# A change to a kernel

A Trainium2 kernel in raw Bass. Each change is traced through the code before it is run; then its result is given, and at the end why.

## The inputs

From the reference program:

~~~python
kernel_name = 'mk_conv_preact_d2_conv_nchw512_8159a9'
_drawn_inputs = setup_inputs
def setup_inputs(seed: int = 0):
    np.random.seed(seed)
    _w = jnp.asarray
    def _rec_inputs():
        import jax
        import jax.numpy as jnp
        _gk = jax.random.key(seed)
        x = -0.0005207 + 1.001 * jax.random.normal(jax.random.fold_in(_gk, 1), (1, 512, 64, 64), jnp.float32)
        return x
    x = _rec_inputs()
    def _L0_conv_setup():
        import jax, jax.numpy as jnp
        import numpy as np
        HEADS = 8
        def _conv1x1(x, w, gain):
            return jnp.einsum('bcxy,oc->boxy', x, w * gain)
        key = jax.random.key(seed)
        ks = jax.random.split(key, 5)
        B, C, H, W = (1, 512, 64, 64)
        dim_inner = 512
        fmap = jax.random.normal(ks[0], (B, C, H, W), jnp.float32)
        wq = jax.random.normal(ks[1], (dim_inner, C), jnp.float32)
        wk = jax.random.normal(ks[2], (dim_inner, C), jnp.float32)
        wv = jax.random.normal(ks[3], (dim_inner, C), jnp.float32)
        wo = jax.random.normal(ks[4], (C, dim_inner), jnp.float32)
        return {'fmap': fmap, 'wq': wq, 'wk': wk, 'wv': wv, 'wo': wo}
    _L0_conv_all = _L0_conv_setup()
    _L0_conv_in = {k: v for k, v in _L0_conv_all.items() if k in ('wq', 'wk', 'wv', 'wo', )}
    del _L0_conv_all
    def _L1_conv_setup():
        import jax, jax.numpy as jnp
        import numpy as np
        SCOPE = 63
        IN_CHANNELS = 512
        DAMP = 0.12
        STD = 8.0
        def _mexican_hat(scope, damping, std):
            x = jnp.arange(scope, dtype=jnp.float32) - (scope - 1) / 2.0
            norm = damping * (2.0 / (jnp.sqrt(3.0 * std) * np.pi ** 0.25))
            k = norm * (1.0 - (x / std) ** 2) * jnp.exp(-x ** 2 / (2.0 * std ** 2))
            return k[None, None, :]
        def _pad_roll(k, in_channels, scope):
            pad_left = (in_channels - scope) // 2
            pad_right = in_channels - scope - pad_left
            padded = jnp.concatenate([jnp.zeros((pad_left,), k.dtype), k, jnp.zeros((pad_right,), k.dtype)])
            return jnp.roll(padded, in_channels // 2 + 1)
        key = jax.random.key(seed)
        activations = jax.random.normal(key, (32, IN_CHANNELS, 56, 56), dtype=jnp.float32)
        inhibition_filter = _mexican_hat(SCOPE, DAMP, STD)
        return {'activations': activations, 'inhibition_filter': inhibition_filter}
    _L1_conv_all = _L1_conv_setup()
    _L1_conv_in = {k: v for k, v in _L1_conv_all.items() if k in ('inhibition_filter', )}
    del _L1_conv_all
    return {
        "x": x,
        "L0_conv_wq": _L0_conv_in["wq"],
        "L0_conv_wk": _L0_conv_in["wk"],
        "L0_conv_wv": _L0_conv_in["wv"],
        "L0_conv_wo": _L0_conv_in["wo"],
        "L1_conv_inhibition_filter": _L1_conv_in["inhibition_filter"],
    }
def setup_inputs(seed=0):
    import zlib
    import numpy as np
    out = dict(_drawn_inputs(seed))
    spreads = {}
    factors = {}
    for name, (base, spread) in spreads.items():
        noise = np.random.default_rng([zlib.crc32(name.encode()), seed]).standard_normal(out[name].shape)
        drawn = base * np.exp(spread * noise) if base else spread * noise
        out[name] = jnp.asarray(drawn.astype(out[name].dtype))
    for name, factor in factors.items():
        out[name] = (out[name] * factor).astype(out[name].dtype)
    return out
~~~

## The kernel

This version passes the check below. Parts that the changes do not touch are left out, as marked.

~~~python
from contextlib import ExitStack
import concourse.bass as bass
from concourse import mybir
F32 = mybir.dt.float32
F32R = mybir.dt.float32r
ALU = mybir.AluOpType
ACT = mybir.ActivationFunctionType
AX = mybir.AxisListType
C = 512
N = 4096
HEADS = 8
D = C // HEADS
P = 128
CT = C // P
CONVOLUTION_ORDER = (1, 2, 3, 0)
CH = 512
NCH = N // CH
GAIN = float(C) ** -0.5
SCOPE = 63
GN_EPS = 1e-5
TILES = (HEADS // 2) * NCH
JT = N // P
UNITS = 2 * (CH // P) * NCH
STEP = 4
STEPS = JT // STEP
UNITS_OF_STEPS = (8, 8, 8, 9, 9, 9, 9, 4)
PSLOTS = 8
POOL_SLOTS = (1, 2, 3, 5, 6, 7)
DVE_JTS = [j for j in range(JT) if j % PSLOTS not in POOL_SLOTS]
POOL_JTS = [j for j in range(JT) if j % PSLOTS in POOL_SLOTS]
DVE_OPS = len(DVE_JTS) - 1
POOL_OPS = len(POOL_JTS) - 1
KM_DMAS, KAB_DMAS, QM_DMAS, QAB_DMAS = 4, 7, 2, 6
def wait(engine, semaphore, count):
    if not isinstance(count, int) or count > 0:
        engine.wait_ge(semaphore, count)
def group_statistics(nc, sem, stats, mv, ex, psum, gmat, root, mean, rstd, ready):
    step = sem("gn_step")
    sums = sem("gn_sums")
    rooted = sem("gn_root")
    def vector(dve):
# ... lines 42 to 51 left out
        dve.wait_ge(step, CT + 4)
        nc.vector.tensor_tensor(ex[:, :, 1], psum[:, :, 1], ex[:, :, 0], ALU.subtract).then_inc(step, 1)
        dve.wait_ge(step, CT + 5)
        nc.vector.tensor_scalar(root[:, :, 0], ex[:, :, 1], GN_EPS, None, ALU.add).then_inc(step, 1)
# ... lines 56 to 65 left out
        dve.wait_ge(ready, 1)
    def tensor(pe):
        pe.wait_ge(step, CT + 2)
        nc.tensor.matmul(psum[:, :, :].rearrange("p m s -> p (m s)"), gmat[:, :],
                         mv[:, :, :].rearrange("p m s -> p (m s)"), start=True, stop=True).then_inc(sums, 1)
    def scalar(act):
        act.wait_ge(step, CT + 6)
        nc.scalar.activation(root[:, :, 1], root[:, :, 0], ACT.Sqrt).then_inc(rooted, 1)
    return vector, tensor, scalar
def projections(nc, x, wq_t, wk_t, wv_t, gmat_d, sel_d, q_s, k_s, v_s, aa_s):
    with ExitStack() as ctx:
        def sb(name, shape, dt=F32):
            return ctx.enter_context(nc.sbuf_tensor(name, shape, dt))
        def sem(name):
            return ctx.enter_context(nc.semaphore(name))
# ... lines 81 to 102 left out
        acc = ctx.enter_context(nc.psum_tensor("p1_acc", [P, 4, CH], F32))
        aa_ps = ctx.enter_context(nc.psum_tensor("p1_aa", [P, CH], F32))
        gn_ps = ctx.enter_context(nc.psum_tensor("p1_gn", [P, CT, 2], F32))
        x_loaded = [[sem(f"p1_x_loaded{m}{half}") for half in "ab"] for m in range(CT)]
        consts_loaded = sem("p1_consts_loaded")
# ... lines 108 to 131 left out
        block = ctx.enter_context(nc.Block())
        weights = (wq_t, wk_t, wv_t)
        raw = (w_raw[:, 0, :, :], w_raw[:, 1, :, :], v_and_sq[:, :, :])
        def wait_bank(pe, n, p):
            m, kind = divmod((p - 4) % 12, 3)
            before = n if p >= 4 else n - 1
            if kind == 2:
                wait(pe, v_done, 4 * before + m + 1)
            else:
                wait(pe, qk_lo_done, 8 * before + 2 * m + kind + 1)
        @block.sync
        def _(sp):
            sp.dma_start(gmat[:, :], gmat_d).then_inc(consts_loaded, 16)
            sp.dma_start(sel_raw[:, :, :], sel_d).then_inc(consts_loaded, 16)
            for m in range(CT):
                for half in range(2):
                    cols = slice(half * N // 2, (half + 1) * N // 2)
                    sp.dma_start(x_sb[:, m, cols], x[m * P:(m + 1) * P, cols]).then_inc(x_loaded[m][half], 16)
            for w in range(3):
                sp.dma_start(raw[w], weights[w].rearrange("(c p) o -> p c o", p=P)).then_inc(w_loaded[w], 16)
            def store(k, slot):
                n = 2 * k + slot
                for m in range(CT):
                    for kind, dst in enumerate((q_s, k_s)):
                        sp.wait_ge(qk_lo_done, 8 * n + 2 * m + kind + 1)
                        for h in range(2):
                            sp.dma_start(dst[2 * m + h, :, :, bass.ts(n, CH)].rearrange("s c n -> c s n"),
                                         qk_st[h * D:(h + 1) * D, kind, :, :].bitcast(F32)
                                         ).then_inc(qk_stored[kind], 16)
                    sp.wait_ge(v_done, 4 * n + m + 1)
                    sp.dma_start(v_s[:, :, 4 * n + m, :].rearrange("q p d -> p q d"),
                                 v_st[:, m % 2, :].rearrange("p (q d) -> p q d", q=CT)
                                 ).then_inc(v_stored[m % 2], 16)
                sp.wait_ge(aa_lo_done, n + 1)
                sp.dma_start(aa_s[:, :, bass.ts(n, CH)], aa_st[:, slot, :, :].bitcast(F32)).then_inc(aa_stored[slot], 16)
            with sp.Fori(0, NCH // 2, 1) as k:
                store(k, 0)
                store(k, 1)
            for s in range(2):
                sp.wait_ge(qk_stored[s], 32 * CT * NCH)
                sp.wait_ge(v_stored[s], 16 * CT * NCH // 2)
                sp.wait_ge(aa_stored[s], 16 * NCH // 2)
        @block.scalar
        def _(act):
            act.wait_ge(consts_loaded, 32)
            nc.scalar.copy(sel[:, :, :], sel_raw[:, :, :]).then_inc(sel_done, 1)
            def weight_hi(w):
                act.wait_ge(w_loaded[w], 16)
                nc.scalar.copy(w_hi[:, w, :, :], raw[w]).then_inc(w_hi_done, 1)
            def normalised_hi(n, slot):
                wait(act, qk_ready, 8 * (n - 1))
                wait(act, v_ready, 4 * (n - 1))
                for m in range(CT):
                    act.wait_ge(xn_done, CT * n + m + 1)
                    nc.scalar.copy(xn_hi[:, slot, m, :], xn[:, m, :]).then_inc(xn_hi_done, 1)
            def evacuate(k, slot, prepare=True):
                n = 2 * k + slot
                for m in range(CT):
                    for kind in range(2):
                        p = 3 * m + kind
                        act.wait_ge(qk_ready, 8 * n + 2 * m + kind + 1)
                        wait(act, qk_stored[kind], 32 * (4 * n + m))
                        nc.scalar.mul(qk_st[:, kind, 0, :], acc[:, p % 4, :], GAIN).then_inc(qk_hi_done, 1)
                        if kind == 0:
                            wait(act, sq_lo_done, 4 * n + m - 1)
                            wait(act, sq_used, 4 * n + m - 1)
                            for part in (sq, sq_hi):
                                nc.scalar.activation(part[:, m % 2, :], acc[:, p % 4, :], ACT.Square,
                                                     scale=GAIN).then_inc(sq_done, 1)
                    act.wait_ge(v_ready, 4 * n + m + 1)
                    wait(act, v_stored[m % 2], 16 * (2 * n + m // 2))
                    nc.scalar.mul(v_st[:, m % 2, :], acc[:, (3 * m + 2) % 4, :], GAIN).then_inc(v_done, 1)
                    if m == 1 and prepare:
                        normalised_hi(n + 1, 1 - slot)
                act.wait_ge(sq_used, 4 * (n + 1))
                wait(act, aa_stored[slot], 16 * k)
                nc.scalar.copy(aa_st[:, slot, 0, :], aa_ps[0:HEADS, :]).then_inc(aa_hi_done, 1)
            weight_hi(0)
            gn_scalar(act)
            normalised_hi(0, 0)
            weight_hi(1)
            weight_hi(2)
            normalised_hi(1, 1)
            act.wait_ge(w_lo_done[2], 1)
            evacuate(0, 0, prepare=False)
            evacuate(0, 1)
            evacuate(1, 0)
            with act.Fori(0, NCH // 2 - 2, 1) as k:
                evacuate(k + 1, 1)
                evacuate(k + 2, 0)
            evacuate(NCH // 2 - 1, 1, prepare=False)
        @block.vector
        def _(dve):
            for m in range(CT):
                for k in range(NCH):
                    if k % (NCH // 2) == 0:
                        dve.wait_ge(x_loaded[m][k // (NCH // 2)], 16)
                    nc.vector.bn_stats(stats[:, m, k, :], x_sb[:, m, k * CH:(k + 1) * CH]).then_inc(stats_done, 1)
            dve.wait_ge(stats_done, CT * NCH)
            gn_vector(dve)
            def normalise(n):
                wait(dve, xn_lo_done, CT * n)
                for m in range(CT):
                    nc.vector.tensor_scalar(xn[:, m, :], x_sb[:, m, bass.ts(n, CH)], mean[:, m:m + 1],
                                            rstd[:, m:m + 1], ALU.subtract, ALU.mult).then_inc(xn_done, 1)
            def normalised_lo(n, slot):
                for m in range(CT):
                    dve.wait_ge(xn_hi_done, CT * n + m + 1)
                    nc.vector.tensor_tensor(xn_lo[:, slot, m, :], xn[:, m, :], xn_hi[:, slot, m, :].bitcast(F32),
                                            ALU.subtract).then_inc(xn_lo_done, 1)
            def evacuate(k, slot, prepare=True):
                n = 2 * k + slot
                for m in range(CT):
                    if m == 0 and prepare:
                        normalise(n + 1)
                    for kind in range(2):
                        dve.wait_ge(qk_hi_done, 8 * n + 2 * m + kind + 1)
                        if kind == 0:
                            dve.wait_ge(sq_done, 2 * (4 * n + m + 1))
                        nc.vector.scalar_tensor_tensor(
                            out=qk_st[:, kind, 1, :], in0=acc[:, (3 * m + kind) % 4, :], scalar=GAIN,
                            in1=qk_st[:, kind, 0, :].bitcast(F32), op0=ALU.mult,
                            op1=ALU.subtract).then_inc(qk_lo_done, 1)
                    if m == 1 and prepare:
                        normalised_lo(n + 1, 1 - slot)
                dve.wait_ge(aa_hi_done, n + 1)
                nc.vector.tensor_tensor(aa_st[:, slot, 1, :], aa_ps[0:HEADS, :],
                                        aa_st[:, slot, 0, :].bitcast(F32), ALU.subtract).then_inc(aa_lo_done, 1)
            normalise(0)
            normalised_lo(0, 0)
            dve.wait_ge(w_hi_done, 3)
            nc.vector.tensor_tensor(w_lo[:, 2, :, :], raw[2], w_hi[:, 2, :, :].bitcast(F32),
                                    ALU.subtract).then_inc(w_lo_done[2], 1)
            normalise(1)
            normalised_lo(1, 1)
            evacuate(0, 0, prepare=False)
            with dve.Fori(0, NCH // 2 - 1, 1) as k:
                evacuate(k, 1)
                evacuate(k + 1, 0)
            evacuate(NCH // 2 - 1, 1, prepare=False)
        @block.gpsimd
        def _(pool):
            def split_squares(n):
                for m in range(CT):
                    pool.wait_ge(sq_done, 2 * (4 * n + m + 1))
                    wait(pool, sq_used, 4 * n + m - 1)
                    nc.gpsimd.tensor_tensor(sq_lo[:, m % 2, :], sq[:, m % 2, :],
                                            sq_hi[:, m % 2, :].bitcast(F32), ALU.subtract).then_inc(sq_lo_done, 1)
            for w in range(2):
                pool.wait_ge(w_hi_done, w + 1)
                nc.gpsimd.tensor_tensor(w_lo[:, w, :, :], raw[w], w_hi[:, w, :, :].bitcast(F32),
                                        ALU.subtract).then_inc(w_lo_done[w], 1)
            split_squares(0)
            with pool.Fori(0, NCH - 1, 1) as k:
                split_squares(k + 1)
        @block.tensor
        def _(pe):
            pe.wait_ge(consts_loaded, 32)
            gn_tensor(pe)
            def group(n, slot, p):
                m, kind = divmod(p, 3)
                if isinstance(n, int) and n == 0:
                    pe.wait_ge(w_lo_done[kind], 1)
                wait_bank(pe, n, p)
                cols = slice(m * P, (m + 1) * P)
                for i in range(3 * CT):
                    c, term = divmod(i, 3)
                    if p == 0 and term == 0:
                        pe.wait_ge(xn_lo_done, CT * n + c + 1)
                    if kind == 2:
                        stationary = (xn_lo if term == 2 else xn_hi)[:, slot, c, cols]
                        moving = (w_lo if term == 1 else w_hi)[:, 2, c, :]
                    else:
                        stationary = (w_lo if term == 2 else w_hi)[:, kind, c, cols]
                        moving = (xn_lo if term == 1 else xn_hi)[:, slot, c, :]
                    last = nc.tensor.matmul(acc[:, p % 4, :], stationary, moving,
                                            start=(i == 0), stop=(i == 3 * CT - 1))
                last.then_inc(v_ready if kind == 2 else qk_ready, 1)
            def chunk(k, slot):
                n = 2 * k + slot
                for m in range(CT):
                    for kind in range(3):
                        group(n, slot, 3 * m + kind)
                    pe.wait_ge(sq_lo_done, 4 * n + m + 1)
                    if m == 0:
                        wait(pe, aa_lo_done, n)
                    nc.tensor.matmul(aa_ps[:, :], sel[:, m, :], sq_hi[:, m % 2, :], start=(m == 0), stop=False)
                    last = nc.tensor.matmul(aa_ps[:, :], sel[:, m, :], sq_lo[:, m % 2, :],
                                            start=False, stop=(m == CT - 1))
                    last.then_inc(sq_used, 1)
            pe.wait_ge(sel_done, 1)
            chunk(0, 0)
            with pe.Fori(0, NCH // 2 - 1, 1) as k:
                chunk(k, 1)
                chunk(k + 1, 0)
            chunk(NCH // 2 - 1, 1)
def attention(nc, ident_d, q_s, k_s, v_s, aa_s, o_s):
    with ExitStack() as ctx:
        def sb(name, shape, dt=F32):
            return ctx.enter_context(nc.sbuf_tensor(name, shape, dt))
        def sem(name):
            return ctx.enter_context(nc.semaphore(name))
# ... lines 334 to 352 left out
        scores = ctx.enter_context(nc.psum_tensor("p2_scores", [P, 2, 2, CH], F32))
        max_ps = ctx.enter_context(nc.psum_tensor("p2_max", [P, 2, CH], F32))
        out_ps = ctx.enter_context(nc.psum_tensor("p2_out", [P, CH], F32))
        misc_ps = ctx.enter_context(nc.psum_tensor("p2_misc", [P, CH], F32))
        consts_loaded = sem("p2_consts_loaded")
# ... lines 358 to 381 left out
        block = ctx.enter_context(nc.Block())
        def dve_ops_through(jt):
            return max(DVE_JTS.index(jt), 1)
        def pool_ops_through(jt):
            return max(POOL_JTS.index(jt), 1)
        def units_of(step):
            return range(sum(UNITS_OF_STEPS[:step]), sum(UNITS_OF_STEPS[:step + 1]))
# ... lines 389 to 409 left out
            def load_q_max(pair, chunk, slot):
                for h in range(2):
                    sp.dma_start(q_max[0:D, slot, h, :].bitcast(F32),
                                 q_s[2 * pair + h, 0, :, bass.ts(chunk, CH)]).then_inc(qm_loaded[slot], 16)
# ... lines 414 to 430 left out
            def queries_ahead(pair, t, slot, maxima=True):
                tile = NCH * pair + t
                sp.wait_ge(scores_ready, JT * tile + 1)
                if maxima:
                    load_q_max((tile + 2) // NCH, (tile + 2) % NCH, slot)
                load_q((tile + 1) // NCH, (tile + 1) % NCH, 1 - slot)
            def plain_tiles(pair):
                with sp.Fori(0, (NCH - 2) // 2, 1) as k:
                    for slot in range(2):
                        queries_ahead(pair, 2 * k + slot, slot)
# ... lines 441 to 456 left out
        def _(pe):
            pe.wait_ge(consts_loaded, 16)
            pe.wait_ge(ones_set, 1)
            pe.wait_ge(q_max_set, 1)
            def maximum_unit(tile, slot, u, out, start=False):
                c, h, s = u // 8, (u % 8) // 4, u % 4
                if u == 0:
# ... lines 464 to 466 left out
                if not start:
                    wait(pe, max_read, UNITS * (tile - 1) + u - 1)
                elif u >= 4 and u % 2 == 0:
                    pe.wait_ge(first_max_read, u // 2 - 1)
                nc.tensor.matmul(out, q_max[:, slot, h, s * P:(s + 1) * P],
                                 k_max[:, h, c * CH:(c + 1) * CH], start=True, stop=True).then_inc(max_ready, 1)
            def turn_maxima(tile, first=False):
                pe.wait_ge(r_ready, tile + 1)
                if not first:
                    pe.wait_ge(den_inverted, 2 * (tile - 1))
                nc.tensor.matmul(misc_ps[0:2 * CH // P, 0:P], r_col[:, :], ident[:, :],
                                 start=True, stop=True).then_inc(r_turned, 1)
            def score(tile, slot, jt, h, start):
                if h == 0 and not (start and jt < 2):
# ... lines 481 to 486 left out
                if h == 1:
                    last.then_inc(scores_ready, 1)
            def times_v(tile, jt):
                pe.wait_ge(probs_ready, JT * tile + jt + 1)
                for h in range(2):
                    last = nc.tensor.matmul(out_ps[h * D:(h + 1) * D, :], v_sb[:, jt, h * D:(h + 1) * D],
                                            probs[:, jt % PSLOTS, h, :], start=(jt == 0), stop=(jt == JT - 1))
                last.then_inc(probs_used, 1)
            def denominators(tile):
                pe.wait_ge(den_summed, tile + 1)
                pe.wait_ge(r_copied, tile + 2 if tile is not TILES - 1 else TILES)
                for h in range(2):
                    last = nc.tensor.matmul(misc_ps[h * D:(h + 1) * D, :], ones[:, :], den_sum[:, h, :],
                                            start=True, stop=True)
                last.then_inc(den_ready, 1)
            def attend(tile, slot, start=False, maxima=True):
                pe.wait_ge(qab_loaded[slot], 16 * QAB_DMAS * (tile // 2 + 1))
                pe.wait_ge(r_loaded[slot], 32 * (tile // 2 + 1))
# ... lines 505 to 539 left out
        def _(act):
            def exponentials(tile, jt, start):
                act.wait_ge(scores_ready, JT * tile + jt + 1)
                if not (start and jt < PSLOTS):
                    act.wait_ge(probs_used, JT * tile + jt - PSLOTS + 1)
                    before = tile if jt >= PSLOTS else tile - 1
                    j = (jt - PSLOTS) % JT
                    if j in POOL_JTS:
                        act.wait_ge(pool_added, POOL_OPS * before + pool_ops_through(j))
                    else:
                        act.wait_ge(dve_added, DVE_OPS * before + dve_ops_through(j))
                nc.scalar.activation(probs[:, jt % PSLOTS, :, :], scores[:, jt % 2, :, :], ACT.Exp,
                                     scale=0.25).then_inc(probs_ready, 1)
            def copy_out(tile, first=False):
                act.wait_ge(probs_used, JT * (tile + 1))
                if not first:
                    act.wait_ge(normalised, tile)
                nc.scalar.copy(out_raw[:, :], out_ps[:, :]).then_inc(out_copied, 1)
            def store(tile, slot):
                act.wait_ge(normalised, tile + 1)
                act.dma_start(o_s[tile, :, :], out_norm[:, slot, :]).then_inc(out_stored[slot], 16)
            def load_r(tile, slot):
                act.wait_ge(r_copied, tile + 1)
                for h in range(2):
                    act.dma_start(q_two[D + 2:D + 3, slot, h, :].rearrange("o (s n) -> o s n", n=P).bitcast(F32),
                                  r_row[4 * h:4 * h + 4, slot, :].bitcast(F32)).then_inc(r_loaded[slot], 16)
            def attend(tile, slot, start=False, maxima=True):
                for jt in range(JT):
                    exponentials(tile, jt, start)
                    if jt == JT - 2 and maxima:
                        load_r(tile + 1, 1 - slot)
                    if jt == STEP and not start:
                        copy_out(tile - 1)
                    if jt == JT - 1 and not start:
                        store(tile - 1, 1 - slot)
            act.wait_ge(q_two_set, 1)
            load_r(0, 0)
            attend(0, 0, start=True)
            attend(1, 1)
            attend(2, 0)
            with act.Fori(0, (TILES - 4) // 2, 1) as k:
                attend(2 * k + 3, 1)
                attend(2 * k + 4, 0)
            attend(TILES - 1, 1, maxima=False)
            copy_out(TILES - 1)
            store(TILES - 1, 1)
            for s in range(2):
                act.wait_ge(out_stored[s], 16 * TILES // 2)
        @block.vector
        def _(dve):
            nc.vector.memset(q_max[D:D + 2, :, :, :].bitcast(F32), 1.0).then_inc(q_max_set, 1)
            nc.vector.memset(ones[:, :], 1.0).then_inc(ones_set, 1)
            def maximum_unit(tile, u):
                c, h, s = u // 8, (u % 8) // 4, u % 4
                if u == 0:
                    dve.wait_ge(r_ready, tile)
                dve.wait_ge(max_ready, UNITS * tile + u + 1)
                nc.vector.tensor_reduce(row_max[:, 4 * h + s, c:c + 1], max_ps[:, u % 2, :], AX.X,
                                        ALU.max).then_inc(max_read, 1)
            def row_maxima(tile, first=False):
                if first:
                    dve.wait_ge(first_max_read, UNITS // 2)
# ... lines 602 to 604 left out
                nc.vector.tensor_reduce(r_col[:, :], row_max[:, :, :], AX.X, ALU.max).then_inc(r_ready, 1)
            def copy_maxima(tile, half):
                slot = half[1]
                dve.wait_ge(r_turned, tile + 1)
                dve.wait_ge(r_loaded[slot], 32 * half[0])
                nc.vector.tensor_scalar(r_row[:, slot, :], misc_ps[0:2 * CH // P, 0:P], -1.0, None,
                                        ALU.mult).then_inc(r_copied, 1)
# ... lines 612 to 620 left out
            def sum_denominators(tile, slot):
# ... lines 622 to 626 left out
                dve.wait_ge(den_summed, tile + 1)
            def invert(tile, part):
                if part == 0:
                    dve.wait_ge(den_ready, tile + 1)
                    dve.wait_ge(normalised, tile)
                cols = slice(part * CH // 2, (part + 1) * CH // 2)
                nc.vector.reciprocal(den_inv[:, cols], misc_ps[:, cols]).then_inc(den_inverted, 1)
            def normalise(tile, half):
                slot = half[1]
                dve.wait_ge(den_inverted, 2 * (tile + 1))
                dve.wait_ge(out_copied, tile + 1)
                dve.wait_ge(out_stored[slot], 16 * half[0])
                nc.vector.tensor_tensor(out_norm[:, slot, :], out_raw[:, :], den_inv[:, :],
                                        ALU.mult).then_inc(normalised, 1)
            def attend(k, slot, start=False, maxima=True):
                tile = 2 * k + slot
                before = (k, 0) if slot else (k - 1, 1)
# ... lines 644 to 679 left out
        @block.gpsimd
        def _(pool):
            nc.gpsimd.memset(q_two[D:D + 3, :, :, :].bitcast(F32), 1.0).then_inc(q_two_set, 1)
            nc.gpsimd.memset(k_two[D:D + 3, :, :].bitcast(F32), 1.0).then_inc(k_two_set, 1)
            def add_up(tile, slot, first=False):
                for k, jt in enumerate(POOL_JTS[1:], 1):
                    pool.wait_ge(probs_ready, JT * tile + jt + 1)
                    pool.wait_ge(pool_added, POOL_OPS * tile + k - 1)
                    if k == 1 and not first:
                        pool.wait_ge(den_summed, tile - 1)
                    before = probs[:, POOL_JTS[0], :, :] if k == 1 else den_pool[:, slot, :, :]
                    nc.gpsimd.tensor_tensor(den_pool[:, slot, :, :], before, probs[:, jt % PSLOTS, :, :],
                                            ALU.add).then_inc(pool_added, 1)
            add_up(0, 0, first=True)
            add_up(1, 1, first=True)
            with pool.Fori(0, (TILES - 2) // 2, 1) as k:
                add_up(2 * k + 2, 0)
                add_up(2 * k + 3, 1)
def output_and_convolution(nc, x, wo_t, gmat_d, taps_d, o_s, z):
    with ExitStack() as ctx:
        def sb(name, shape, dt=F32):
            return ctx.enter_context(nc.sbuf_tensor(name, shape, dt))
        def sem(name):
            return ctx.enter_context(nc.semaphore(name))
        y_sb = sb("p3_y", [P, CT, N])
        w_hi = sb("p3_w_hi", [P, CT, C], F32R)
        w_lo = sb("p3_w_lo", [P, CT, C], F32R)
        w_raw = sb("p3_w_raw", [P, CT, C])
        o_raw = sb("p3_o_raw", [P, 2, CT, CH])
        o_hi = sb("p3_o_hi", [P, 2, CT, CH], F32R)
        o_lo = sb("p3_o_lo", [P, 2, CT, CH], F32R)
        x_res = sb("p3_x_res", [P, 2, CT, CH])
        gmat = sb("p3_gmat", [P, P])
        taps = sb("p3_taps", [P, 3 * P])
        taps_hi = sb("p3_taps_hi", [P, 3 * P], F32R)
        taps_lo = sb("p3_taps_lo", [P, 3 * P], F32R)
        stats = sb("p3_stats", [P, CT, NCH, 6])
        mv = sb("p3_mv", [P, CT, 2])
        ex = sb("p3_ex", [P, CT, 2])
        root = sb("p3_root", [P, CT, 2])
        mean = sb("p3_mean", [P, CT])
        rstd = sb("p3_rstd", [P, CT])
        acc = ctx.enter_context(nc.psum_tensor("p3_acc", [P, CT, CH], F32))
        gn_ps = ctx.enter_context(nc.psum_tensor("p3_gn", [P, CT, 2], F32))
        yn, yn_hi, yn_lo, z_st = o_raw, o_hi, o_lo, x_res
        consts_loaded = sem("p3_consts_loaded")
        w_loaded = [sem(f"p3_w_loaded{c}") for c in range(CT)]
        w_hi_done = sem("p3_w_hi_done")
        w_lo_done = sem("p3_w_lo_done")
        o_first_loaded = [sem(f"p3_o_first_loaded{c}") for c in range(CT)]
        o_loaded = [sem(f"p3_o_loaded{s}") for s in range(2)]
        x_loaded = [sem(f"p3_x_loaded{s}") for s in range(2)]
        o_hi_done = sem("p3_o_hi_done")
        o_lo_done = sem("p3_o_lo_done")
        wo_ready = sem("p3_wo_ready")
        y_done = sem("p3_y_done")
        stats_done = sem("p3_stats_done")
        gn_ready = sem("p3_gn_ready")
        taps_hi_done = sem("p3_taps_hi_done")
        taps_lo_done = sem("p3_taps_lo_done")
        yn_done = sem("p3_yn_done")
        yn_hi_done = sem("p3_yn_hi_done")
        yn_lo_done = sem("p3_yn_lo_done")
        conv_ready = sem("p3_conv_ready")
        z_done = sem("p3_z_done")
        z_stored = [sem(f"p3_z_stored{s}") for s in range(2)]
        gn_vector, gn_tensor, gn_scalar = group_statistics(
            nc, lambda n: sem("p3_" + n), stats, mv, ex, gn_ps, gmat, root, mean, rstd, gn_ready)
        block = ctx.enter_context(nc.Block())
        @block.sync
        def _(sp):
            o_tiles = o_s.rearrange("(q t) p n -> t p q n", t=NCH)
            def load_o(n, slot):
                sp.dma_start(o_raw[:, slot, :, :], o_tiles[n, :, :, :]).then_inc(o_loaded[slot], 16)
            def load_x(n, slot):
                sp.dma_start(x_res[:, slot, :, :],
                             x[:, bass.ts(n, CH)].rearrange("(m p) n -> p m n", p=P)).then_inc(x_loaded[slot], 16)
            for c in range(CT):
                sp.dma_start(w_raw[:, c, :], wo_t[c * P:(c + 1) * P, :]).then_inc(w_loaded[c], 16)
                sp.dma_start(o_raw[:, 0, c, :], o_tiles[0, :, c, :]).then_inc(o_first_loaded[c], 16)
            load_o(1, 1)
            load_x(0, 0)
            load_x(1, 1)
            sp.dma_start(gmat[:, :], gmat_d).then_inc(consts_loaded, 16)
            sp.dma_start(taps[:, :], bass.AP(tensor=taps_d.tensor, offset=P - 1,
                                             ap=[[C - 1, P], [1, 3 * P]])).then_inc(consts_loaded, 16)
            with sp.Fori(0, (NCH - 2) // 2, 1) as k:
                for slot in range(2):
                    sp.wait_ge(o_lo_done, CT * (2 * k + slot + 1))
                    load_o(2 * k + slot + 2, slot)
                    sp.wait_ge(y_done, CT * (2 * k + slot + 1))
                    load_x(2 * k + slot + 2, slot)
            def store(n, slot):
                sp.wait_ge(z_done, CT * (n + 1))
                sp.dma_start(z[:, bass.ts(n, CH)].rearrange("(m p) n -> p m n", p=P),
                             z_st[:, slot, :, :]).then_inc(z_stored[slot], 16)
            with sp.Fori(0, NCH // 2 - 1, 1) as k:
                store(2 * k, 0)
                store(2 * k + 1, 1)
            store(NCH - 2, 0)
            for position, m in enumerate(CONVOLUTION_ORDER):
                sp.wait_ge(z_done, CT * (NCH - 1) + position + 1)
                sp.dma_start(z[m * P:(m + 1) * P, (NCH - 1) * CH:], z_st[:, 1, m, :]).then_inc(z_stored[1], 16)
            sp.wait_ge(z_stored[0], 16 * NCH // 2)
            sp.wait_ge(z_stored[1], 16 * (NCH // 2 - 1 + CT))
        @block.scalar
        def _(act):
            def split(n, slot, loads=None):
                if loads is not None:
                    act.wait_ge(o_loaded[slot], 16 * loads)
                    wait(act, wo_ready, CT * (n - 1))
                for c in range(CT):
                    if loads is None:
                        act.wait_ge(w_loaded[c], 16)
                        nc.scalar.copy(w_hi[:, c, :], w_raw[:, c, :]).then_inc(w_hi_done, 1)
                        act.wait_ge(o_first_loaded[c], 16)
                    nc.scalar.copy(o_hi[:, slot, c, :], o_raw[:, slot, c, :]).then_inc(o_hi_done, 1)
            split(0, 0)
            split(1, 1, loads=1)
            with act.Fori(0, NCH // 2 - 1, 1) as k:
                split(2 * k + 2, 0, loads=k + 1)
                split(2 * k + 3, 1, loads=k + 2)
            act.wait_ge(consts_loaded, 32)
            nc.scalar.copy(taps_hi[:, :], taps[:, :]).then_inc(taps_hi_done, 1)
            gn_scalar(act)
            def normalised_hi(k, slot):
                n = 2 * k + slot
                wait(act, conv_ready, CT * (n - 1))
                if isinstance(n, int) and n < 2:
                    act.wait_ge(wo_ready, CT * NCH)
                for m in range(CT):
                    act.wait_ge(yn_done, CT * n + m + 1)
                    nc.scalar.copy(yn_hi[:, slot, m, :], yn[:, slot, m, :]).then_inc(yn_hi_done, 1)
            normalised_hi(0, 0)
            normalised_hi(0, 1)
            with act.Fori(0, NCH // 2 - 1, 1) as k:
                normalised_hi(k + 1, 0)
                normalised_hi(k + 1, 1)
        @block.vector
        def _(dve):
            def split(n, slot, first=False):
                for c in range(CT):
                    if first:
                        dve.wait_ge(w_hi_done, c + 1)
                        nc.vector.tensor_tensor(w_lo[:, c, :], w_raw[:, c, :], w_hi[:, c, :].bitcast(F32),
                                                ALU.subtract).then_inc(w_lo_done, 1)
                    dve.wait_ge(o_hi_done, CT * n + c + 1)
                    nc.vector.tensor_tensor(o_lo[:, slot, c, :], o_raw[:, slot, c, :],
                                            o_hi[:, slot, c, :].bitcast(F32), ALU.subtract).then_inc(o_lo_done, 1)
            def statistics(n, m):
                dve.wait_ge(y_done, CT * n + m + 1)
                nc.vector.bn_stats(stats[:, m, n, :], y_sb[:, m, bass.ts(n, CH)]).then_inc(stats_done, 1)
            def residual(n, k, slot):
                dve.wait_ge(x_loaded[slot], 16 * (k + 1))
                for m in range(CT):
                    dve.wait_ge(wo_ready, CT * n + m + 1)
                    nc.vector.scalar_tensor_tensor(
                        out=y_sb[:, m, bass.ts(n, CH)], in0=acc[:, m, :], scalar=GAIN,
                        in1=x_res[:, slot, m, :], op0=ALU.mult, op1=ALU.add).then_inc(y_done, 1)
                    if m:
                        statistics(n, m - 1)
                statistics(n, CT - 1)
            split(0, 0, first=True)
            with dve.Fori(0, NCH // 2 - 1, 1) as k:
                split(2 * k + 1, 1)
                residual(2 * k, k, 0)
                split(2 * k + 2, 0)
                residual(2 * k + 1, k, 1)
            split(NCH - 1, 1)
            residual(NCH - 2, NCH // 2 - 1, 0)
            dve.wait_ge(taps_hi_done, 1)
            nc.vector.tensor_tensor(taps_lo[:, :], taps[:, :], taps_hi[:, :].bitcast(F32),
                                    ALU.subtract).then_inc(taps_lo_done, 1)
            residual(NCH - 1, NCH // 2 - 1, 1)
            dve.wait_ge(stats_done, CT * NCH)
            gn_vector(dve)
            def normalise(k, slot):
                n = 2 * k + slot
                wait(dve, yn_lo_done, CT * (n - 1))
                for m in range(CT):
                    nc.vector.tensor_scalar(yn[:, slot, m, :], y_sb[:, m, bass.ts(n, CH)], mean[:, m:m + 1],
                                            rstd[:, m:m + 1], ALU.subtract, ALU.mult).then_inc(yn_done, 1)
            def normalised_lo(k, slot):
                for m in range(CT):
                    dve.wait_ge(yn_hi_done, CT * (2 * k + slot) + m + 1)
                    nc.vector.tensor_tensor(yn_lo[:, slot, m, :], yn[:, slot, m, :],
                                            yn_hi[:, slot, m, :].bitcast(F32), ALU.subtract).then_inc(yn_lo_done, 1)
            def finish(k, slot):
                wait(dve, z_stored[slot], 16 * k)
                for position, m in enumerate(CONVOLUTION_ORDER):
                    dve.wait_ge(conv_ready, CT * (2 * k + slot) + position + 1)
                    nc.vector.tensor_tensor(z_st[:, slot, m, :], acc[:, m, :],
                                            y_sb[:, m, bass.ts(2 * k + slot, CH)], ALU.add).then_inc(z_done, 1)
            normalise(0, 0)
            normalised_lo(0, 0)
            normalise(0, 1)
            normalised_lo(0, 1)
            def follow(k, slot):
                normalise(k + 1, slot)
                finish(k, slot)
                normalised_lo(k + 1, slot)
            follow(0, 0)
            follow(0, 1)
            with dve.Fori(0, NCH // 2 - 2, 1) as k:
                follow(k + 1, 0)
                follow(k + 1, 1)
            finish(NCH // 2 - 1, 0)
            finish(NCH // 2 - 1, 1)
        @block.tensor
        def _(pe):
            def project(k, slot):
                for m in range(CT):
                    wait(pe, y_done, 8 * k + (m + 1 if slot else 0))
                    cols = slice(m * P, (m + 1) * P)
                    for i in range(3 * CT):
                        c, term = divmod(i, 3)
                        if m == 0 and term == 0:
                            if isinstance(k, int) and k + slot == 0:
                                pe.wait_ge(w_lo_done, c + 1)
                            pe.wait_ge(o_lo_done, CT * (2 * k + slot) + c + 1)
                        last = nc.tensor.matmul(acc[:, m, :],
                                                (w_lo if term == 2 else w_hi)[:, c, cols],
                                                (o_lo if term == 1 else o_hi)[:, slot, c, :],
                                                start=(i == 0), stop=(i == 3 * CT - 1))
                    last.then_inc(wo_ready, 1)
            def convolve(k, slot):
                for position, m in enumerate(CONVOLUTION_ORDER):
                    wait(pe, z_done, 8 * k + (position + 1 if slot else 0))
                    for i in range(9):
                        source, term = divmod(i, 3)
                        cols = slice((2 - source) * P, (3 - source) * P)
                        if term == 0 and position == 0:
                            pe.wait_ge(yn_lo_done, CT * (2 * k + slot) + source + 1)
                        elif i == 0 and position == 1:
                            pe.wait_ge(yn_lo_done, CT * (2 * k + slot + 1))
                        last = nc.tensor.matmul(acc[:, m, :], (taps_lo if term == 2 else taps_hi)[:, cols],
                                                (yn_lo if term == 1 else yn_hi)[:, slot, (m + source - 1) % CT, :],
                                                start=(i == 0), stop=(i == 8))
                    last.then_inc(conv_ready, 1)
            project(0, 0)
            project(0, 1)
            with pe.Fori(0, NCH // 2 - 1, 1) as k:
                project(k + 1, 0)
                project(k + 1, 1)
            pe.wait_ge(consts_loaded, 32)
            gn_tensor(pe)
            pe.wait_ge(y_done, CT * NCH)
            pe.wait_ge(taps_lo_done, 1)
            convolve(0, 0)
            convolve(0, 1)
            with pe.Fori(0, NCH // 2 - 1, 1) as k:
                convolve(k + 1, 0)
                convolve(k + 1, 1)
def build(nc, x, wq_t, wk_t, wv_t, wo_t, taps, gmat, sel, ident, z):
    q_s = nc.dram_tensor("q_scratch", [HEADS, 2, D, N], F32, kind="Internal").ap()
    k_s = nc.dram_tensor("k_scratch", [HEADS, 2, D, N], F32, kind="Internal").ap()
    v_s = nc.dram_tensor("v_scratch", [HEADS // 2, P, JT, P], F32, kind="Internal").ap()
    aa_s = nc.dram_tensor("aa_scratch", [HEADS, 2, N], F32, kind="Internal").ap()
    o_s = nc.dram_tensor("o_scratch", [TILES, P, CH], F32, kind="Internal").ap()
    projections(nc, x, wq_t, wk_t, wv_t, gmat, sel, q_s, k_s, v_s, aa_s)
    attention(nc, ident, q_s, k_s, v_s, aa_s, o_s)
    output_and_convolution(nc, x, wo_t, gmat, taps, o_s, z)
def kernel(x, L0_conv_wq, L0_conv_wk, L0_conv_wv, L0_conv_wo, L1_conv_inhibition_filter):
    import numpy as np
    import concourse.bacc as bacc
    from concourse.bass_utils import run_bass_kernel_spmd
# ... lines 946 to 961 left out
    args = [nc.dram_tensor(k, a.shape, F32, kind="ExternalInput").ap() for k, a in arrays.items()]
    z = nc.dram_tensor("z_out", (C, N), F32, kind="ExternalOutput").ap()
# ... lines 964 to 967 left out
~~~

## The check

Each version is built for the chip and then run in the instruction-level simulator with its race detector on. The run must end, and the outputs must be finite and agree with the reference within bounds. A version can fail by a data race, a semaphore race, a deadlock, NaN or inf, wrong values, a read of memory that it has not written, or a refusal by the build. The simulator fills memory that was never written with NaN and refuses most reads of bytes that still belong to an earlier tile.

## Change 1, to the kernel above

~~~diff
--- before.py
+++ after.py
@@ -12,11 +12,11 @@
 D = C // HEADS
 P = 128
 CT = C // P
-CONVOLUTION_ORDER = (1, 2, 3, 0)
 CH = 512
 NCH = N // CH
 GAIN = float(C) ** -0.5
 SCOPE = 63
+REACH = SCOPE // 2
 GN_EPS = 1e-5
 TILES = (HEADS // 2) * NCH
 JT = N // P
@@ -710,9 +710,10 @@
         o_lo = sb("p3_o_lo", [P, 2, CT, CH], F32R)
         x_res = sb("p3_x_res", [P, 2, CT, CH])
         gmat = sb("p3_gmat", [P, P])
-        taps = sb("p3_taps", [P, 3 * P])
-        taps_hi = sb("p3_taps_hi", [P, 3 * P], F32R)
-        taps_lo = sb("p3_taps_lo", [P, 3 * P], F32R)
+        taps = sb("p3_taps", [P, 2, P])
+        taps_hi = sb("p3_taps_hi", [P, 2, P], F32R)
+        taps_lo = sb("p3_taps_lo", [P, 2, P], F32R)
+        near = sb("p3_near", [P, 2, CT, CH], F32R)
         stats = sb("p3_stats", [P, CT, NCH, 6])
         mv = sb("p3_mv", [P, CT, 2])
         ex = sb("p3_ex", [P, CT, 2])
@@ -737,6 +738,8 @@
         gn_ready = sem("p3_gn_ready")
         taps_hi_done = sem("p3_taps_hi_done")
         taps_lo_done = sem("p3_taps_lo_done")
+        zeros_set = sem("p3_zeros_set")
+        near_loaded = [sem(f"p3_near_loaded{s}") for s in range(2)]
         yn_done = sem("p3_yn_done")
         yn_hi_done = sem("p3_yn_hi_done")
         yn_lo_done = sem("p3_yn_lo_done")
@@ -761,24 +764,47 @@
             load_x(0, 0)
             load_x(1, 1)
             sp.dma_start(gmat[:, :], gmat_d).then_inc(consts_loaded, 16)
-            sp.dma_start(taps[:, :], bass.AP(tensor=taps_d.tensor, offset=P - 1,
-                                             ap=[[C - 1, P], [1, 3 * P]])).then_inc(consts_loaded, 16)
+            def load_taps(row, part, first, rows, offset):
+                sp.dma_start(taps[row:row + rows, part, :],
+                             bass.AP(tensor=taps_d.tensor, offset=P - 1 + first * (C - 1) + offset * P,
+                                     ap=[[C - 1, rows], [1, P]])).then_inc(consts_loaded, 16)
+            sp.wait_ge(zeros_set, 3)
+            load_taps(0, 0, 0, P, 1)
+            for half in range(2):
+                load_taps(half * P // 2, 1, P - REACH, REACH, 2)
+                load_taps(half * P // 2 + REACH, 1, 0, REACH, 0)
             with sp.Fori(0, (NCH - 2) // 2, 1) as k:
                 for slot in range(2):
                     sp.wait_ge(o_lo_done, CT * (2 * k + slot + 1))
                     load_o(2 * k + slot + 2, slot)
                     sp.wait_ge(y_done, CT * (2 * k + slot + 1))
                     load_x(2 * k + slot + 2, slot)
+            def load_near(n, slot):
+                for half, (source, done) in enumerate(((yn_hi, yn_hi_done), (yn_lo, yn_lo_done))):
+                    sp.wait_ge(done, CT * (n + 1))
+                    row = half * P // 2
+                    for rows, channels, shift in ((slice(row, row + REACH), slice(P - REACH, P), 1),
+                                                  (slice(row + REACH, row + 2 * REACH), slice(0, REACH), -1)):
+                        inner, outer = (slice(1, CT), 0) if shift == 1 else (slice(0, CT - 1), CT - 1)
+                        first, last = (slice(0, CT - 1), CT - 1) if shift == 1 else (slice(1, CT), 0)
+                        sp.dma_start(near[rows, slot, inner, :].bitcast(F32),
+                                     source[channels, slot, first, :].bitcast(F32)).then_inc(near_loaded[slot], 16)
+                        sp.dma_start(near[rows, slot, outer, :].bitcast(F32),
+                                     source[channels, slot, last, :].bitcast(F32)).then_inc(near_loaded[slot], 16)
             def store(n, slot):
                 sp.wait_ge(z_done, CT * (n + 1))
                 sp.dma_start(z[:, bass.ts(n, CH)].rearrange("(m p) n -> p m n", p=P),
                              z_st[:, slot, :, :]).then_inc(z_stored[slot], 16)
+            load_near(0, 0)
+            load_near(1, 1)
             with sp.Fori(0, NCH // 2 - 1, 1) as k:
                 store(2 * k, 0)
+                load_near(2 * k + 2, 0)
                 store(2 * k + 1, 1)
+                load_near(2 * k + 3, 1)
             store(NCH - 2, 0)
-            for position, m in enumerate(CONVOLUTION_ORDER):
-                sp.wait_ge(z_done, CT * (NCH - 1) + position + 1)
+            for m in range(CT):
+                sp.wait_ge(z_done, CT * (NCH - 1) + m + 1)
                 sp.dma_start(z[m * P:(m + 1) * P, (NCH - 1) * CH:], z_st[:, 1, m, :]).then_inc(z_stored[1], 16)
             sp.wait_ge(z_stored[0], 16 * NCH // 2)
             sp.wait_ge(z_stored[1], 16 * (NCH // 2 - 1 + CT))
@@ -799,8 +825,8 @@
             with act.Fori(0, NCH // 2 - 1, 1) as k:
                 split(2 * k + 2, 0, loads=k + 1)
                 split(2 * k + 3, 1, loads=k + 2)
-            act.wait_ge(consts_loaded, 32)
-            nc.scalar.copy(taps_hi[:, :], taps[:, :]).then_inc(taps_hi_done, 1)
+            act.wait_ge(consts_loaded, 16 * 6)
+            nc.scalar.copy(taps_hi[:, :, :], taps[:, :, :]).then_inc(taps_hi_done, 1)
             gn_scalar(act)
             def normalised_hi(k, slot):
                 n = 2 * k + slot
@@ -848,8 +874,11 @@
             split(NCH - 1, 1)
             residual(NCH - 2, NCH // 2 - 1, 0)
             dve.wait_ge(taps_hi_done, 1)
-            nc.vector.tensor_tensor(taps_lo[:, :], taps[:, :], taps_hi[:, :].bitcast(F32),
+            dve.wait_ge(zeros_set, 3)
+            nc.vector.tensor_tensor(taps_lo[:, 0, :], taps[:, 0, :], taps_hi[:, 0, :].bitcast(F32),
                                     ALU.subtract).then_inc(taps_lo_done, 1)
+            nc.vector.tensor_tensor(taps_lo[0:P // 2, 1, :], taps[0:P // 2, 1, :],
+                                    taps_hi[0:P // 2, 1, :].bitcast(F32), ALU.subtract).then_inc(taps_lo_done, 1)
             residual(NCH - 1, NCH // 2 - 1, 1)
             dve.wait_ge(stats_done, CT * NCH)
             gn_vector(dve)
@@ -859,32 +888,43 @@
                 for m in range(CT):
                     nc.vector.tensor_scalar(yn[:, slot, m, :], y_sb[:, m, bass.ts(n, CH)], mean[:, m:m + 1],
                                             rstd[:, m:m + 1], ALU.subtract, ALU.mult).then_inc(yn_done, 1)
-            def normalised_lo(k, slot):
-                for m in range(CT):
-                    dve.wait_ge(yn_hi_done, CT * (2 * k + slot) + m + 1)
-                    nc.vector.tensor_tensor(yn_lo[:, slot, m, :], yn[:, slot, m, :],
-                                            yn_hi[:, slot, m, :].bitcast(F32), ALU.subtract).then_inc(yn_lo_done, 1)
             def finish(k, slot):
                 wait(dve, z_stored[slot], 16 * k)
-                for position, m in enumerate(CONVOLUTION_ORDER):
-                    dve.wait_ge(conv_ready, CT * (2 * k + slot) + position + 1)
+                for m in range(CT):
+                    dve.wait_ge(conv_ready, CT * (2 * k + slot) + m + 1)
                     nc.vector.tensor_tensor(z_st[:, slot, m, :], acc[:, m, :],
                                             y_sb[:, m, bass.ts(2 * k + slot, CH)], ALU.add).then_inc(z_done, 1)
             normalise(0, 0)
-            normalised_lo(0, 0)
             normalise(0, 1)
-            normalised_lo(0, 1)
-            def follow(k, slot):
-                normalise(k + 1, slot)
-                finish(k, slot)
-                normalised_lo(k + 1, slot)
-            follow(0, 0)
-            follow(0, 1)
+            for slot in range(2):
+                normalise(1, slot)
+                finish(0, slot)
             with dve.Fori(0, NCH // 2 - 2, 1) as k:
-                follow(k + 1, 0)
-                follow(k + 1, 1)
+                for slot in range(2):
+                    normalise(k + 2, slot)
+                    finish(k + 1, slot)
             finish(NCH // 2 - 1, 0)
             finish(NCH // 2 - 1, 1)
+        @block.gpsimd
+        def _(pool):
+            nc.gpsimd.memset(taps[:, 1, :], 0.0).then_inc(zeros_set, 1)
+            nc.gpsimd.memset(near[:, :, :, :].bitcast(F32), 0.0).then_inc(zeros_set, 1)
+            pool.wait_ge(zeros_set, 2)
+            nc.gpsimd.memset(taps_lo[P // 2:P, 1, :].bitcast(F32), 0.0).then_inc(zeros_set, 1)
+            pool.wait_ge(zeros_set, 3)
+            def normalised_lo(n, slot):
+                wait(pool, conv_ready, CT * (n - 1))
+                if isinstance(n, int):
+                    pool.wait_ge(wo_ready, CT * NCH)
+                for m in range(CT):
+                    pool.wait_ge(yn_hi_done, CT * n + m + 1)
+                    nc.gpsimd.tensor_tensor(yn_lo[:, slot, m, :], yn[:, slot, m, :],
+                                            yn_hi[:, slot, m, :].bitcast(F32), ALU.subtract).then_inc(yn_lo_done, 1)
+            normalised_lo(0, 0)
+            normalised_lo(1, 1)
+            with pool.Fori(0, NCH // 2 - 1, 1) as k:
+                normalised_lo(2 * k + 2, 0)
+                normalised_lo(2 * k + 3, 1)
         @block.tensor
         def _(pe):
             def project(k, slot):
@@ -903,28 +943,26 @@
                                                 start=(i == 0), stop=(i == 3 * CT - 1))
                     last.then_inc(wo_ready, 1)
             def convolve(k, slot):
-                for position, m in enumerate(CONVOLUTION_ORDER):
-                    wait(pe, z_done, 8 * k + (position + 1 if slot else 0))
-                    for i in range(9):
-                        source, term = divmod(i, 3)
-                        cols = slice((2 - source) * P, (3 - source) * P)
-                        if term == 0 and position == 0:
-                            pe.wait_ge(yn_lo_done, CT * (2 * k + slot) + source + 1)
-                        elif i == 0 and position == 1:
-                            pe.wait_ge(yn_lo_done, CT * (2 * k + slot + 1))
-                        last = nc.tensor.matmul(acc[:, m, :], (taps_lo if term == 2 else taps_hi)[:, cols],
-                                                (yn_lo if term == 1 else yn_hi)[:, slot, (m + source - 1) % CT, :],
-                                                start=(i == 0), stop=(i == 8))
-                    last.then_inc(conv_ready, 1)
+                for m in range(CT):
+                    wait(pe, z_done, 8 * k + (m + 1 if slot else 0))
+                    pe.wait_ge(yn_lo_done, CT * (2 * k + slot) + m + 1)
+                    for i, (weight, moving) in enumerate(((taps_hi, yn_hi), (taps_hi, yn_lo), (taps_lo, yn_hi))):
+                        nc.tensor.matmul(acc[:, m, :], weight[:, 0, :], moving[:, slot, m, :],
+                                         start=(i == 0), stop=False)
+                pe.wait_ge(near_loaded[slot], 16 * 8 * (k + 1))
+                for m in range(CT):
+                    nc.tensor.matmul(acc[:, m, :], taps_hi[:, 1, :], near[:, slot, m, :], start=False, stop=False)
+                    nc.tensor.matmul(acc[:, m, :], taps_lo[:, 1, :], near[:, slot, m, :],
+                                     start=False, stop=True).then_inc(conv_ready, 1)
             project(0, 0)
             project(0, 1)
             with pe.Fori(0, NCH // 2 - 1, 1) as k:
                 project(k + 1, 0)
                 project(k + 1, 1)
-            pe.wait_ge(consts_loaded, 32)
+            pe.wait_ge(consts_loaded, 16 * 6)
             gn_tensor(pe)
             pe.wait_ge(y_done, CT * NCH)
-            pe.wait_ge(taps_lo_done, 1)
+            pe.wait_ge(taps_lo_done, 2)
             convolve(0, 0)
             convolve(0, 1)
             with pe.Fori(0, NCH // 2 - 1, 1) as k:
~~~

### Trace

1. The diff in order.
- `CONVOLUTION_ORDER` goes and `REACH` = 31 comes.
- `taps`, `taps_hi` and `taps_lo` become [128, 2, 128]. `near` [128, 2, 4, 512] F32R is new.
- Semaphores `zeros_set` and `near_loaded[2]` are new.
- Sync: five tap loads behind `zeros_set`, `load_near` before and between stores, and last stores in order of m.
- Scalar: `consts_loaded` threshold 96 and a 3-D copy.
- Vector: `taps_lo` in two parts, `normalised_lo` removed, loops rewritten.
- GpSimd: a new block with three memsets and `normalised_lo`.
- Tensor: `convolve` rewritten, with thresholds 96 and 2.

2. Do the new tap blocks equal the old columns? The old element at row p, column j read flat index 127 + 511p + j. The new one reads `P - 1 + first * (C - 1) + offset * P`, plus 511r + j, which is the old row first + r, column offset·128 + j.
- Part 0 takes offset 1, the old `source` 1 block (columns 128 to 255).
- The previous tile, `source` 0, used columns 256 to 383. It is now offset 2 with rows 97 to 127.
- The next tile, `source` 2, used columns 0 to 127. It is now offset 0 with rows 0 to 30.

The largest index, 127 + 511·127 + 383, is the old maximum, so no load runs further than before.

3. Is cutting to 31 rows exact? The reference filter has 63 taps. Padding puts its centre at 224 + 31 = 255, and the roll of 257 moves it to 0, so it reaches 31 channels each way. Output j from row p of the previous tile lies at distance 128 + j − p, which needs p ≥ 97 + j; the next tile needs p ≤ j − 97 ≤ 30. Both row ranges suffice. The host lines that make the array are left out; index 255 + o − p modulo 512 for the centre block agrees with a padded filter centred at 255.

4. Are the rows of part 1 and `near` paired? For half 0, rows 0–30 hold previous-tile taps, 31–61 next-tile taps, and 62–63 stay zero. Half 1 repeats this at 64. `load_near` with shift 1 copies source channels 97–127 to rows 0–30: `near` tiles 1..3 from source 0..2, and tile 0 from 3. Shift −1 copies channels 0–30 to rows 31–61: tiles 0..2 from 1..3, and tile 3 from 0. This matches the old `(m + source - 1) % CT`. Half 0 is `yn_hi`, half 1 `yn_lo`. `taps_hi[:, 1]` gives hi·hi plus hi·lo. `taps_lo[:, 1]` has its upper half zero, so it gives lo·hi only. The same three products result as before.

5. Who writes every byte of these operands first? `taps[:, 1, :]` and all of `near` are cleared by GpSimd. Sync waits for `zeros_set` 3 before any load into either. Part 0 of `taps` is loaded over 128 rows. Scalar waits `16 * 6`: one `gmat` load plus five tap loads is 96. `taps_lo[64:128, 1]` is cleared by the third memset; Vector writes the rest, after `zeros_set` 3. PE waits `taps_lo_done` 2, which carries Vector's observation of the clear. No unwritten byte is read.

6. Can `near_loaded` be met early? One `load_near` issues 2·2·2 = 8 DMAs, 128 increments. PE waits `16 * 8 * (k + 1)`: 128 at k=0, 512 at k=3. Slot 0 gets n = 0, 2, 4, 6 and slot 1 gets 1, 3, 5, 7, the loop running k = 0..2. The Trainium skill's DMA page warns that two DMAs sharing a semaphore make intermediate values meaningless, but the full total of a batch is what is awaited. The next batch on a slot follows `store(2k)`, which waits `z_done`. That follows `conv_ready`, and so PE's earlier wait. No other batch can fill the count.

7. Is `near` overwritten while read? `load_near(2, 0)` comes after `store(0, 0)` waits `z_done` 4, hence four `conv_ready` increments, each on the last `near` matmul of its bank. PE matmuls complete in program order, so those reads are over. The middle trip, `load_near(5, 1)` after `store(3, 1)`, has the same form with 16.

8. Are `yn_hi` and `yn_lo` overwritten while DMAs read them? Scalar at n=2 waits `conv_ready` 4, and GpSimd has the same wait. PE waits `near_loaded[0]` 128 before any `conv_ready` of chunk 0, so the copies have landed. For n = 0 and 1, both wait `wo_ready` 32, which covers the projection's reads of `o_hi` and `o_lo`. Inside the GpSimd loop n is no int, and `wait` issues the expression 4(2k+1).

9. Is `yn` safe now that its reader is another engine? `normalise(1, 0)` (n=2) waits `yn_lo_done` 4; GpSimd finished its subtract only after `yn_hi_done`, so both readers are done. GpSimd reads `yn` after `yn_hi_done`, which follows `yn_done`. Its inputs are SBUF, not PSUM, and its tiles are written lane by lane, so no core-to-core dependency arises among these subtracts themselves.

10. Could the engines block? Vector normalises n=0, 1, then 2 at `yn_lo_done` 4, then `finish(0)`. GpSimd's n=0 and n=1 need no convolution. Sync's two initial near loads need counts 4 and 8, both reachable before any store. Convolution 0 then runs. For chunk 2, Sync stores 0 and waits hi and lo 12; Vector has already normalised 2, and Scalar and GpSimd pass at `conv_ready` 4. Vector's loop, k = 0..1, normalises 4..7 while finishing 2..5, then finishes 6 and 7. At normalise(4) it waits 12, which needs chunk 0 finished, and it is. Chunk 7 needs near batch 7, issued after `store(5)`; `finish(5)` does not need it. No cycle.

11. PSUM: four groups stay open in `acc`, one per bank, since `acc[:, m, :]` is 2 KiB. Each has one start at i=0. PE's first write of chunk 1 bank m waits `z_done` m+1; slot 0 waits 8k, all of the preceding chunk. Vector reads bank m only after its last matmul's `conv_ready`. Thus no clearing of a neighbour's bits and no bank collision. The final increments, m = 0..3, match `finish` and the last four stores, and `z_stored[1]` ends at 7·16.

12. Legality and space: `near` adds 16 KiB and the taps shrink; the printed tiles come to about 172 KiB. DMAs to odd partition starts such as 31 and 95 step partitions in dim 0 alone, with equal [31, 3, 512] or [31, 512] shapes. Engine operands start at 0 or 64. The bitcasts keep DMAs F32 on both sides, so no cast on HWDGE. `group_statistics` is partly left out, and its new threshold 96 still covers `gmat`.

13. No fault was found. The riskiest access is the DMA refill of `near`, closed by `sp.wait_ge(z_done, CT * (n + 1))` in `store` just before it, with the batch counted by `pe.wait_ge(near_loaded[slot], 16 * 8 * (k + 1))`. The remaining doubt is the unseen host array. The forecast is that the version passes.

Verdict before the run: it passes the check (chance of passing: 88 in 100).

### Result

The version passed the check.

## Why change 1 passed

A near version was refused by the build:

~~~text
ValueError: only gpsimd can initiate dmas that cast (dtypes that differ, or float32r to float32r), but attempted to cast in_=AP(tensor=SBTensorHandle(name='p3_o_hi', shape=VecI64([128, 2, 4, 512]), dtype=dt.float32r, base_partition=0, manual_sbuf_range=None, manual_base_name=None, donated_from=None), offset=397312, ap=[[4096, 31], [512, 3], [1, 512]], const_val=None, runtime_checks=(), dep_tracking_offset=None) to out=AP(tensor=SBTensorHandle(name='p3_near', shape=VecI64([128, 2, 4, 512]), dtype=dt.float32r, base_partition=0, manual_sbuf_range=None, manual_base_name=None, donated_from=None), offset=512, ap=[[4096, 31], [512, 3], [1, 512]], const_val=None, runtime_checks=(), dep_tracking_offs [cut]
~~~

From that version to this one (the hunks that bear on the fault; 2 others are left out):

~~~diff
--- before.py
+++ after.py
@@ -788,8 +788,8 @@
                         inner, outer = (slice(1, CT), 0) if shift == 1 else (slice(0, CT - 1), CT - 1)
                         first, last = (slice(0, CT - 1), CT - 1) if shift == 1 else (slice(1, CT), 0)
-                        sp.dma_start(near[rows, slot, inner, :],
-                                     source[channels, slot, first, :]).then_inc(near_loaded[slot], 16)
-                        sp.dma_start(near[rows, slot, outer, :],
-                                     source[channels, slot, last, :]).then_inc(near_loaded[slot], 16)
+                        sp.dma_start(near[rows, slot, inner, :].bitcast(F32),
+                                     source[channels, slot, first, :].bitcast(F32)).then_inc(near_loaded[slot], 16)
+                        sp.dma_start(near[rows, slot, outer, :].bitcast(F32),
+                                     source[channels, slot, last, :].bitcast(F32)).then_inc(near_loaded[slot], 16)
             def store(n, slot):
                 sp.wait_ge(z_done, CT * (n + 1))
~~~

The place most easily broken is the set of copies into `near`. Source and destination are both float32r tiles, and the queue is `nc.sync`. The lines that keep it legal are `near[rows, slot, inner, :].bitcast(F32)` with `source[channels, slot, first, :].bitcast(F32)`, and the same pair for `outer`.

The near version issued these DMAs without the bitcasts. The build refused it: "only gpsimd can initiate dmas that cast (dtypes that differ, or float32r to float32r)". The message names `p3_o_hi`, the tensor behind `yn_hi`, copied to `p3_near` with pattern 31 by 3 by 512, so it is the `inner` copy. Equal dtypes do not help, because float32r to float32r counts as a cast. The rule comes from the message; the Trainium skill's DMA page agrees that a float32r destination always casts and that casts need GpSimd.

The 2 other hunks that differ are left out above, and this message does not concern them; what the near version would do past the build is not run.

In the passing version, refill order also holds: `store` waits `z_done` before the next `load_near` on that slot, and PE waits for the full batch of 128.

On a chip. No chip run of this version is shown, and a pass in the simulator leaves that open.

The trace in hindsight. The forecast was right. Step 12 met the deciding line: "The bitcasts keep DMAs F32 on both sides, so no cast on HWDGE." Steps 6 to 8 close the refill of `near` and the reuse of `yn_hi` and `yn_lo`.

Step 10, on the Vector loop, holds on a recount. Normalising chunk 4 waits `yn_lo_done` 4·3 = 12, chunks 0 to 2; the chunk-2 subtract waits `conv_ready` 4, so chunk 0's convolution is indeed needed. The ranges recount as stated.

The pass settles the doubt about the host array, which rested on left-out lines.

To carry over. When a change adds a DMA between two float32r tiles on the sync queue, check that both sides are bitcast to float32, since float32r to float32r counts as a cast that only GpSimd may issue.
